# Expert stage regrouped into four-block loop trips with paired row transfers, and gather waits moved in the attention Pool program

A Trainium2 kernel in raw Bass, reviewed for correctness before it was run.

## The reference

~~~python
import numpy as np
import jax
import jax.numpy as jnp
def _softmax(x, axis=-1):
    return jax.nn.softmax(x, axis=axis)
def _gelu(x):
    return jax.nn.gelu(x, approximate=True)
def _silu(x):
    return jax.nn.silu(x)
def _sigmoid(x):
    return jax.nn.sigmoid(x)
def _layernorm(x, axis=-1, eps=1e-05):
    m = jnp.mean(x, axis=axis, keepdims=True)
    v = jnp.var(x, axis=axis, keepdims=True)
    return (x - m) / jnp.sqrt(v + eps)
def _scatter_add(tgt, idx, src, axis=0):
    return tgt.at[idx].add(src)
def _segment_sum(src, seg, n):
    return jax.ops.segment_sum(src, seg, n)
kernel_name = 'mk_prb_d1_jaxref_r8_b5f641'
def setup_inputs(seed: int=0):
    np.random.seed(seed)
    _w = jnp.asarray
    def _L0_attn_setup():
        import jax, jax.numpy as jnp
        import numpy as np
        H, HD, D = (16, 64, 128)
        SCALE = HD ** (-0.5)
        TEMP = 1.0
        EPS = 1e-05
        key = jax.random.key(seed)
        ks = jax.random.split(key, 10)
        B, N = (2, 256)
        lim = 1.0 / np.sqrt(D)
        def lin(k, out_d, in_d):
            k1, k2 = jax.random.split(k)
            W = jax.random.uniform(k1, (out_d, in_d), jnp.float32, -lim, lim)
            b = jax.random.uniform(k2, (out_d,), jnp.float32, -lim, lim)
            return (W, b)
        Wq, bq = lin(ks[0], H * HD, D)
        Wk, bk = lin(ks[1], H * HD, D)
        Wv, bv = lin(ks[2], H * HD, D)
        Wo, bo = lin(ks[3], D, H * HD)
        return {'x': jax.random.normal(ks[4], (B, N, D), jnp.float32), 'adaptive_scale': jnp.ones((H,), jnp.float32), 'Wq': Wq, 'bq': bq, 'Wk': Wk, 'bk': bk, 'Wv': Wv, 'bv': bv, 'Wo': Wo, 'bo': bo, 'gamma': jnp.ones((D,), jnp.float32), 'beta': jnp.zeros((D,), jnp.float32)}
    _L0_attn_in = _L0_attn_setup()
    def _L0_ffn_setup():
        import jax, jax.numpy as jnp
        import numpy as np
        B, S, D, H, E = (4, 256, 128, 512, 8)
        EPS = 1e-12
        def _wn(v, g):
            n = jnp.sqrt(jnp.sum(v * v, axis=-1, keepdims=True))
            return v / jnp.maximum(n, EPS) * g[:, None]
        key = jax.random.key(seed)
        ks = jax.random.split(key, 8)
        return {'x': jax.random.normal(ks[0], (B, S, D), dtype=jnp.float32), 'gate_v': jax.random.normal(ks[1], (E, D), dtype=jnp.float32), 'gate_g': jnp.ones((E,), dtype=jnp.float32), 'gate_b': jnp.zeros((E,), dtype=jnp.float32), 'w1_v': jax.random.normal(ks[2], (E, H, D), dtype=jnp.float32), 'w1_g': jnp.ones((E, H), dtype=jnp.float32), 'b1': jnp.zeros((E, H), dtype=jnp.float32), 'w2_v': jax.random.normal(ks[3], (E, D, H), dtype=jnp.float32), 'w2_g': jnp.ones((E, D), dtype=jnp.float32), 'b2': jnp.zeros((E, D), dtype=jnp.float32)}
    _L0_ffn_in = _L0_ffn_setup()
    _d = {'L0_attn_x': _L0_attn_in['x'], 'L0_attn_adaptive_scale': _L0_attn_in['adaptive_scale'], 'L0_attn_Wq': _L0_attn_in['Wq'], 'L0_attn_bq': _L0_attn_in['bq'], 'L0_attn_Wk': _L0_attn_in['Wk'], 'L0_attn_bk': _L0_attn_in['bk'], 'L0_attn_Wv': _L0_attn_in['Wv'], 'L0_attn_bv': _L0_attn_in['bv'], 'L0_attn_Wo': _L0_attn_in['Wo'], 'L0_attn_bo': _L0_attn_in['bo'], 'L0_attn_gamma': _L0_attn_in['gamma'], 'L0_attn_beta': _L0_attn_in['beta'], 'L0_ffn_gate_v': _L0_ffn_in['gate_v'], 'L0_ffn_gate_g': _L0_ffn_in['gate_g'], 'L0_ffn_gate_b': _L0_ffn_in['gate_b'], 'L0_ffn_w1_v': _L0_ffn_in['w1_v'], 'L0_ffn_w1_g': _L0_ffn_in['w1_g'], 'L0_ffn_b1': _L0_ffn_in['b1'], 'L0_ffn_w2_v': _L0_ffn_in['w2_v'], 'L0_ffn_w2_g': _L0_ffn_in['w2_g'], 'L0_ffn_b2': _L0_ffn_in['b2']}
    _x0 = _d['L0_attn_x']
    _d['L0_attn_x'] = jax.random.normal(jax.random.fold_in(jax.random.key(seed), 1), (8, 512, 128), dtype=_x0.dtype)
    del _x0
    return _d
def reference(L0_attn_x, L0_attn_adaptive_scale, L0_attn_Wq, L0_attn_bq, L0_attn_Wk, L0_attn_bk, L0_attn_Wv, L0_attn_bv, L0_attn_Wo, L0_attn_bo, L0_attn_gamma, L0_attn_beta, L0_ffn_gate_v, L0_ffn_gate_g, L0_ffn_gate_b, L0_ffn_w1_v, L0_ffn_w1_g, L0_ffn_b1, L0_ffn_w2_v, L0_ffn_w2_g, L0_ffn_b2):
    def _L0_attn_ref(x, adaptive_scale, Wq, bq, Wk, bk, Wv, bv, Wo, bo, gamma, beta):
        import jax, jax.numpy as jnp
        import numpy as np
        H, HD, D = (16, 64, 128)
        SCALE = HD ** (-0.5)
        TEMP = 1.0
        EPS = 1e-05
        B, N, _ = x.shape
        Q = (x @ Wq.T + bq).reshape(B, N, H, HD)
        K = (x @ Wk.T + bk).reshape(B, N, H, HD)
        V = (x @ Wv.T + bv).reshape(B, N, H, HD)
        scores = jnp.einsum('bnhd,bmhd->bhnm', Q, K)
        scores = scores * (SCALE * adaptive_scale)[None, :, None, None] / TEMP
        w = jax.nn.softmax(scores, axis=-1)
        attn = jnp.einsum('bhnm,bmhd->bnhd', w, V).reshape(B, N, H * HD)
        y = x + (attn @ Wo.T + bo)
        mu = jnp.mean(y, axis=-1, keepdims=True)
        var = jnp.var(y, axis=-1, keepdims=True)
        return (y - mu) / jnp.sqrt(var + EPS) * gamma + beta
    def _L0_ffn_ref(x, gate_v, gate_g, gate_b, w1_v, w1_g, b1, w2_v, w2_g, b2):
        import jax, jax.numpy as jnp
        import numpy as np
        B, S, D, H, E = (4, 256, 128, 512, 8)
        EPS = 1e-12
        def _wn(v, g):
            n = jnp.sqrt(jnp.sum(v * v, axis=-1, keepdims=True))
            return v / jnp.maximum(n, EPS) * g[:, None]
        b, s, d = x.shape
        xf = x.reshape(-1, d)
        gw = _wn(gate_v, gate_g)
        gates = jax.nn.softmax(xf @ gw.T + gate_b, axis=-1)
        top_k = min(2, E)
        _, top_idx = jax.lax.top_k(gates, top_k)
        out = jnp.zeros_like(xf)
        for i in range(E):
            mask = jnp.any(top_idx == i, axis=1).astype(xf.dtype)[:, None]
            xm = xf * mask
            W1 = _wn(w1_v[i], w1_g[i])
            h = xm @ W1.T + b1[i]
            h = h * jax.nn.sigmoid(h)
            W2 = _wn(w2_v[i], w2_g[i])
            out = out + mask * (h @ W2.T + b2[i])
        return out.reshape(b, s, d)
    x = L0_attn_x
    xn = _layernorm(x, axis=-1)
    x = x + _L0_attn_ref(xn, L0_attn_adaptive_scale, L0_attn_Wq, L0_attn_bq, L0_attn_Wk, L0_attn_bk, L0_attn_Wv, L0_attn_bv, L0_attn_Wo, L0_attn_bo, L0_attn_gamma, L0_attn_beta) + _L0_ffn_ref(xn, L0_ffn_gate_v, L0_ffn_gate_g, L0_ffn_gate_b, L0_ffn_w1_v, L0_ffn_w1_g, L0_ffn_b1, L0_ffn_w2_v, L0_ffn_w2_g, L0_ffn_b2)
    return x
_drawn_inputs = setup_inputs
def setup_inputs(seed=0):
    import zlib
    import numpy as np
    out = dict(_drawn_inputs(seed))
    spreads = {'L0_attn_adaptive_scale': (1.0, 0.6),
     'L0_attn_gamma': (1.0, 0.2),
     'L0_attn_beta': (0.0, 0.1),
     'L0_ffn_gate_g': (1.0, 0.2),
     'L0_ffn_gate_b': (0.0, 0.1),
     'L0_ffn_w1_g': (1.0, 0.2),
     'L0_ffn_b1': (0.0, 0.1),
     'L0_ffn_w2_g': (1.0, 0.2),
     'L0_ffn_b2': (0.0, 0.1)}
    factors = {'L0_attn_Wq': 3.48, 'L0_attn_bq': 8.0, 'L0_attn_Wk': 3.457, 'L0_attn_bk': 8.0}
    for name, (base, spread) in spreads.items():
        noise = np.random.default_rng([zlib.crc32(name.encode()), seed]).standard_normal(out[name].shape)
        drawn = base * np.exp(spread * noise) if base else spread * noise
        out[name] = jnp.asarray(drawn.astype(out[name].dtype))
    for name, factor in factors.items():
        out[name] = (out[name] * factor).astype(out[name].dtype)
    return out
~~~

## The kernel before

This version passed the check below.

Parts that the change does not touch are left out, as marked.

~~~python
from contextlib import ExitStack
import concourse.bass as bass
from concourse import mybir
F32 = mybir.dt.float32
F32R = mybir.dt.float32r
BF16 = mybir.dt.bfloat16
I32 = mybir.dt.int32
ALU = mybir.AluOpType
ACT = mybir.ActivationFunctionType
AX = mybir.AxisListType
P = 128
B, N, D = 8, 512, 128
H, HD = 16, 64
E, FH = 8, 512
QT = N // P
NPAIR = H // 2
PAIRS = B * NPAIR
UNITS = PAIRS * 2 * QT
HC = FH // P
SCALE = float(HD) ** -0.5
TILES = B * QT
BLOCKS = (2 * B * N + E * (P - 1)) // P
BLOCKS += BLOCKS % 2
LN_EPS = 1e-5
WN_EPS = 1e-12
QH, QL, KH, KL, VH, VL, WCOLS = 0, 128, 256, 512, 768, 896, 1024
def below(eng, sem, value):
    if not isinstance(value, int) or value > 0:
        eng.wait_ge(sem, value)
def make_identity(nc, ctx, name):
    ident = ctx.enter_context(nc.sbuf_tensor(name, [P, P], F32))
    cleared = ctx.enter_context(nc.semaphore(name + "_cleared"))
    with nc.Block() as block:
        @block.gpsimd
        def _(pool):
            pool.memset(ident[:], 0.0).then_inc(cleared, 1)
            pool.wait_ge(cleared, 1)
            pool.affine_select(out=ident[:], in_=ident[:], compare_op=ALU.not_equal, fill=1.0,
                               base=0, pattern=[[-1, P]], channel_multiplier=1)
    return ident
def prepare_attention(nc, a, t):
    with ExitStack() as ctx:
        def sb(name, shape, dt=F32):
            return ctx.enter_context(nc.sbuf_tensor(name, shape, dt))
        def sem(name):
            return ctx.enter_context(nc.semaphore(name))
        x_in = sb("x_in", [P, 2, QT, P])
# ... lines 48 to 58 left out
        xT_ps = ctx.enter_context(nc.psum_tensor("xT_ps", [P, 2, N], F32))
        wT_ps = ctx.enter_context(nc.psum_tensor("wT_ps", [P, 2, 4, P], F32))
# ... lines 61 to 68 left out
        xn_kept, zeroed, zero_ready = [sem("xn_kept0"), sem("xn_kept1")], sem("zeroed"), sem("zero_ready")
        zeros = sb("zeros", [P, BLOCKS // 8 * P])
        xT_done, wT_done = sem("xT_done"), sem("wT_done")
        x_high, w_high = sem("x_high"), sem("w_high")
        x_v = a["x"].rearrange("b (t p) d -> b p t d", p=P)
        steps = B
        assert steps == NPAIR
        with nc.Block() as block:
            @block.sync
            def _(sp):
# ... lines 79 to 81 left out
                for half in range(2):
                    rows = slice(half * HD, half * HD + HD)
                    sp.dma_start(q_scale[rows, :], a["adaptive_scale"].rearrange("(o r h) -> h o r", h=2, o=1)[half]
                                 .broadcast_to([HD, NPAIR]), allow_slow_non_contiguous=True).then_inc(once, 16)
                    for head in range(2):
                        sp.dma_start(b_in[rows, 1 + head, :], a["bk"].rearrange("(r h p) -> h p r", h=2, p=HD)[head],
                                     allow_slow_non_contiguous=True)\
                            .then_inc(once, 16)
                sp.dma_start(b_in[:, 0, :], a["bq"].rearrange("(r p) -> p r", p=P), allow_slow_non_contiguous=True).then_inc(once, 16)
                sp.wait_ge(zero_ready, 1)
                for part in range(8):
                    sp.dma_start(t.x_rows.rearrange("(g p r) d -> g p (r d)", g=8, p=P)[part], zeros[:]).then_inc(zeroed, 16)
                with sp.Fori(0, steps // 2) as it:
                    for k in range(2):
                        j = it * 2 + k
# ... lines 97 to 103 left out
            def _(dve):
# ... lines 105 to 111 left out
                dve.wait_ge(chain, 2)
                nc.vector.tensor_tensor(out_bias[:, 2:3], out_bias[:, 0:1], out_bias[:, 1:2], ALU.add).then_inc(chain, 1)
                nc.vector.tensor_scalar(q_scale[:], q_scale[:], SCALE, None, ALU.mult).then_inc(chain, 1)
                dve.wait_ge(chain, 4)
# ... lines 116 to 118 left out
                dve.wait_ge(chain, 7)
                with dve.Fori(0, steps // 2) as it:
                    for k in range(2):
                        j = it * 2 + k
# ... lines 123 to 171 left out
            def _(pe):
                pe.sem_inc(w_free, 2)
                pe.sem_inc(xn_free, 2)
                with pe.Fori(0, steps // 2) as it:
                    for k in range(2):
# ... lines 177 to 179 left out
                        for q in range(QT):
                            nc.tensor.transpose(xT_ps[:, k, q * P:q * P + P], xn[:, k, q], t.ident[:])\
                                .then_inc(xT_done, 1)
                        pe.wait_ge(xT_done, j * QT + QT)
                        pe.sem_inc(xn_free, 1)
                        pe.wait_ge(wq_scaled, j + 1)
                        pe.wait_ge(wT_free, j + 1)
                        for i in range(4):
                            nc.tensor.transpose(wT_ps[:, k, i], w_in[:, k, i], t.ident[:]).then_inc(wT_done, 1)
                        pe.wait_ge(wT_done, j * 4 + 4)
                        pe.sem_inc(w_free, 1)
            @block.scalar
            def _(act):
                act.sem_inc(xT_free, 2)
                act.sem_inc(wT_free, 2)
                with act.Fori(0, steps // 2) as it:
                    for k in range(2):
                        j = it * 2 + k
                        act.wait_ge(var_ready, j + 1)
                        nc.scalar.activation(rstd[:, k], mv[:, k, :, 1], ACT.Sqrt, bias=out_bias[:, 3:4]).then_inc(std_ready, 1)
                        act.wait_ge(xT_done, j * QT + QT)
                        nc.scalar.activation(t.xs[:, bass.ds(j * 2 * N, N)], xT_ps[:, k], ACT.Copy).then_inc(x_high, 1)
                        act.wait_ge(wT_done, j * 4 + 4)
# ... lines 203 to 215 left out
def attention(nc, t):
    with ExitStack() as ctx:
        def sb(name, shape, dt=F32):
            return ctx.enter_context(nc.sbuf_tensor(name, shape, dt))
        def psum(name, shape):
            return ctx.enter_context(nc.psum_tensor(name, shape, F32))
        def sem(name):
            return ctx.enter_context(nc.semaphore(name))
# ... lines 224 to 256 left out
        def valid(it, unit, low=0, high=UNITS):
            return not isinstance(it, int) or low <= 16 * it + unit < high
        def pair_ok(it, pair):
            return not isinstance(it, int) or 0 <= 2 * it + pair < PAIRS
        PE_TASKS = {0: ("q", 0, 1), 1: ("k", 0, 1), 3: ("k", 1, 1), 4: ("wo", 0, -1), 5: ("wo", 1, -1), 6: ("v", 0, 1)}
        ACT_TASKS = {1: ("q", 0, 1), 2: ("k", 0, 1), 3: ("q", 1, 1), 5: ("k", 1, 1), 7: ("v", 0, 1)}
        DVE_TASKS = {0: ("v", 0, 0), 2: ("q", 0, 1), 3: ("k", 0, 1), 4: ("q", 1, 1), 6: ("k", 1, 1), 7: ("wo", 0, -1)}
        POOL_TASKS = {3: ("k", 0, 1), 6: ("k", 1, 1)}
# ... lines 265 to 269 left out
        def pe_slot(pe, it, l):
# ... lines 271 to 300 left out
            if found:
# ... lines 302 to 305 left out
                if kind == "q":
                    pe.wait_ge(st_loaded[st], (it + pr // 2 + 1) * 48)
                    below(pe, y_added, pi - 2)
                    nc.tensor.matmul(qo_ps[:], w[:, QH:QH + P], xh, start=True, stop=False)
                    nc.tensor.matmul(qo_ps[:], w[:, QH:QH + P], xl, start=False, stop=False)
                    nc.tensor.matmul(qo_ps[:], w[:, QL:QL + P], xh, start=False, stop=True).then_inc(q_mm, 1)
                elif kind == "k":
                    if head == 0:
                        below(pe, v_low, pi)
                    else:
                        pe.wait_ge(k_copied, pi * 2 + 1)
                    hi = w[:, KH + head * P:KH + head * P + P]
# ... lines 318 to 321 left out
                elif kind == "v":
# ... lines 323 to 329 left out
                    last.then_inc(v_mm, 1)
                else:
                    pe.wait_ge(o_done, pi * 2 + head + 1)
                    if head == 0:
                        pe.wait_ge(wo_loaded[st], (it + pr // 2 + 1) * 16)
                        if pair_ok(it, pr + 2):
                            pe.wait_ge(q_low, pi * 2 + 6)
                        else:
                            pe.wait_ge(y_added, pi)
                    nc.tensor.matmul(qo_ps[:], wo_st[:, st, head * P:head * P + P], o_sb[:, head],
                                     start=head == 0, stop=head == 1).then_inc(wo_mm, 1)
        def act_slot(act, it, l):
            u = it * 16 + l
            if l % 4 == 0 and valid(it, l - 8):
                g = l // 4 - 2
                gi = it * 4 + g
# ... lines 346 to 362 left out
            if found:
                kind, head, pr, pi = found
                st = pr % 2
                if kind == "q":
                    rows = slice(head * HD, head * HD + HD)
                    act.wait_ge(q_mm, pi + 1)
                    below(act, s_done, pi * 8 - 8)
                    nc.scalar.activation(q_sb[rows, st * 2 + head], qo_ps[rows], ACT.Identity, bias=b_st[rows, st, 0:1])\
                        .then_inc(q_high, 1)
                elif kind == "k":
                    act.wait_ge(k_mm, pi * 2 + head + 1)
                    below(act, k_low, pi * 2 + head)
                    nc.scalar.activation(k_full[:], kv_ps[:], ACT.Identity, bias=b_st[:, st, 1 + head:2 + head])\
                        .then_inc(k_copied, 1)
                else:
                    act.wait_ge(v_mm, pi + 1)
                    below(act, pv_done, pi * 2 - 2)
                    nc.scalar.activation(v_sb[:, st, :, :, 0:HD].rearrange("p h c n -> p c h n"),
                                         kv_ps[:].rearrange("p (c h n) -> p c h n", c=QT, h=2), ACT.Copy).then_inc(v_high, 1)
        def dve_slot(dve, it, l):
# ... lines 383 to 388 left out
            if found:
                kind, head, pr, pi = found
                st = pr % 2
                if kind == "q":
                    rows, other = slice(head * HD, head * HD + HD), slice(HD - head * HD, P - head * HD)
                    dve.wait_ge(q_high, pi * 2 + head + 1)
                    nc.vector.scalar_tensor_tensor(q_sb[other, st * 2 + head], qo_ps[rows], b_st[rows, st, 0:1],
                                                   q_sb[rows, st * 2 + head], ALU.add, ALU.subtract).then_inc(q_low, 1)
                elif kind == "k":
                    dve.wait_ge(k_copied, pi * 2 + head + 1)
                    below(dve, s_done, pi * 8 - 8)
                    nc.vector.tensor_copy(kh_sb[:, st * 2 + head], k_full[:]).then_inc(k_high, 1)
                elif kind == "v":
                    dve.wait_ge(v_high, pi + 1)
                    nc.vector.tensor_tensor(v_sb[:, st, :, :, HD:P].rearrange("p h c n -> p c h n"),
                                            kv_ps[:].rearrange("p (c h n) -> p c h n", c=QT, h=2),
                                            v_sb[:, st, :, :, 0:HD].rearrange("p h c n -> p c h n"), ALU.subtract)\
                        .then_inc(v_low, 1)
                else:
                    dve.wait_ge(wo_mm, pi * 2 + 2)
                    below(dve, y_added, pi)
                    acc = t.yacc[:, bass.ds(pi // NPAIR * N, N)]
                    nc.vector.tensor_tensor(acc, qo_ps[:], acc, ALU.add).then_inc(y_added, 1)
            if valid(it, l + 3):
                dve.wait_ge(s_done, u + 4)
                m = (l + 3) % 8
                nc.vector.tensor_reduce(nmax[:, m:m + 1], s_ps[:, (l + 3) % 2], axis=AX.X, op=ALU.max, negate=True)\
                    .then_inc(max_done, 1)
            if valid(it, l):
                g, qt = l // 4, l % 4
                dve.wait_ge(ph_done, u + 1)
                sl = slice(qt * P, qt * P + P)
                nc.vector.tensor_tensor(ptl[:, g % 2, :, sl], t_ps[:, l % 2].rearrange("p (c q) -> p c q", c=QT),
                                        pth[:, g % 2, :, sl], ALU.subtract).then_inc(pl_done, 1)
        def pool_slot(pool, it, l):
            u = it * 16 + l
            if valid(it, l + 1):
                pool.wait_ge(inv_done, u + 2)
                m, pb = (l + 1) % 8, probs[:, (l + 1) % 4]
                nc.gpsimd.tensor_tensor(pb, pb, rinv[:, m:m + 1].broadcast_to([P, N]), ALU.mult).then_inc(norm_done, 1)
            if l % 8 == 4 and pair_ok(it, l // 8):
                st = l // 8 % 2
                i = it + l // 8 // 2
                pool.wait_ge(rows_loaded[st], i * 16 + 16)
                below(pool, picked_stored[st], i * 16)
                pool.indirect_dma_start(picked[:, st], None, t.y_rows, bass.IndirectOffsetOnAxis(ap=row_st[:, st], axis=0))\
                    .then_inc(picked_up[st], 16)
            found = task(it, l, POOL_TASKS)
            if found:
                kind, head, pr, pi = found
                pool.wait_ge(k_high, pi * 2 + head + 1)
                nc.gpsimd.tensor_tensor(kl_sb[:, pr % 2 * 2 + head], k_full[:], kh_sb[:, pr % 2 * 2 + head], ALU.subtract)\
                    .then_inc(k_low, 1)
        def engine_program(eng, slot):
            for l in range(-8, 16):
                slot(eng, 0, l)
            with eng.Fori(1, PAIRS // 2 - 1) as it:
                for l in range(16):
                    slot(eng, it, l)
            for l in range(16, 16 + 16 + 12):
                slot(eng, PAIRS // 2 - 2, l)
        with nc.Block() as block:
            @block.sync
            def _(sp):
                def stage(it, pr):
                    st, pi = pr % 2, it * 2 + pr
                    below(sp, v_mm, pi - 1)
                    below(sp, k_copied, pi * 2 - 2)
                    below(sp, q_low, pi * 2 - 2)
                    sp.dma_start(x_st[:, st].bitcast(F32), t.xs[:, bass.ds(pi // NPAIR * (2 * N), 2 * N)].bitcast(F32)).then_inc(st_loaded[st], 16)
                    sp.dma_start(w_st[:, st].bitcast(F32), t.wall[:, bass.ds(pi % NPAIR * WCOLS, WCOLS)].bitcast(F32)).then_inc(st_loaded[st], 16)
                    sp.dma_start(b_st[:, st], t.bias_all[:, bass.ds(pi % NPAIR, 1), :].rearrange("p o c -> p (o c)"))\
                        .then_inc(st_loaded[st], 16)
                def stage_wo(it, pr):
                    st, pi = pr % 2, it * 2 + pr
                    below(sp, wo_mm, pi * 2 - 2)
                    sp.dma_start(wo_st[:, st], t.wo_all[:, bass.ds(pi % NPAIR * (2 * P), 2 * P)]).then_inc(wo_loaded[st], 16)
                def fetch_rows(it, pr):
                    i = it + pr // 2
                    below(sp, picked_up[pr % 2], i * 16)
                    sp.dma_start(row_st[:, pr % 2], t.token_rows[:, pr % 2, bass.ds(i, 1)]).then_inc(rows_loaded[pr % 2], 16)
                def store_rows(it, pr):
                    i = it + pr // 2
                    sp.wait_ge(picked_up[pr % 2], i * 16 + 16)
                    sp.dma_start(t.picked[pr % 2, bass.ds(i * P, P), :], picked[:, pr % 2]).then_inc(picked_stored[pr % 2], 16)
                stage(0, 0)
                stage(0, 1)
                fetch_rows(0, 0)
                fetch_rows(0, 1)
                for pr in range(2):
# ... lines 479 to 481 left out
                    fetch_rows(0, pr + 2)
                with sp.Fori(1, PAIRS // 2 - 1) as it:
                    for pr in range(2):
                        stage_wo(it, pr)
# ... lines 486 to 488 left out
                for pr in range(2):
                    stage_wo(PAIRS // 2 - 1, pr)
                    store_rows(PAIRS // 2 - 1, pr)
                for s in picked_stored:
                    sp.wait_ge(s, PAIRS // 2 * 16)
            @block.tensor
# ... lines 495 to 505 left out
def finish(nc, a, t, out):
    with ExitStack() as ctx:
        def sb(name, shape, dt=F32):
            return ctx.enter_context(nc.sbuf_tensor("fin_" + name, shape, dt))
        def sem(name):
            return ctx.enter_context(nc.semaphore("fin_" + name))
# ... lines 512 to 515 left out
        rstd = sb("rstd", [P, 2, QT])
        stored = [sem("stored0"), sem("stored1")]
        yn = sb("yn", [P, 2, QT, P])
        picked = sb("picked", [P, 2, 2, N])
        out_sb = sb("out_sb", [P, 2, QT, P])
        gamma, beta, eps = sb("gamma", [P, P]), sb("beta", [P, P]), sb("eps", [P, 1])
        yT_ps = ctx.enter_context(nc.psum_tensor("fin_yT_ps", [P, 2, QT, P], F32))
# ... lines 523 to 528 left out
        with nc.Block() as block:
            @block.sync
            def _(sp):
                for dst, src in ((gamma, "gamma"), (beta, "beta")):
                    sp.dma_start(dst[:], a[src].rearrange("(o n) -> o n", o=1).broadcast_to([P, P])).then_inc(once, 16)
                with sp.Fori(0, B // 2) as it:
                    for k in range(2):
                        sp.wait_ge(block_done, it * 2 + k + 1)
                        sp.dma_start(x_in[:, k], x_v[bass.ds(it * 2 + k, 1)].rearrange("o p t d -> p (o t) d"))\
                            .then_inc(x_loaded[k], 16)
                        for which in range(2):
                            sp.dma_start(picked[:, k, which].rearrange("p (t d) -> p t d", d=P),
                                         t.picked[which].rearrange("(b t p) d -> b p t d", p=P, t=QT)[bass.ds(it * 2 + k, 1)]
                                         .rearrange("o p t d -> p (o t) d")).then_inc(x_loaded[k], 16)
                for s in stored:
                    sp.wait_ge(s, 16 + B // 2 * 16)
            @block.scalar
            def _(act):
                act.wait_ge(eps_set, 1)
                with act.Fori(0, B // 2) as it:
                    for k in range(2):
# ... lines 550 to 555 left out
                        act.dma_start(out_v[bass.ds(j, 1)].rearrange("o p t d -> p (o t) d"), out_sb[:, k])\
                            .then_inc(stored[k], 16)
            @block.tensor
            def _(pe):
# ... lines 560 to 566 left out
            def _(dve):
# ... lines 568 to 572 left out
                with dve.Fori(0, B // 2) as it:
                    for k in range(2):
# ... lines 575 to 597 left out
                        dve.wait_ge(chain, c0 + 2 * QT + 4)
                        nc.vector.tensor_tensor(yn[:, k], yn[:, k], x_in[:, k], ALU.add).then_inc(chain, 1)
                        dve.wait_ge(chain, c0 + 2 * QT + 5)
                        dve.wait_ge(experts_added, j + 1)
                        dve.wait_ge(stored[k], it * 16 + 16)
                        nc.vector.tensor_tensor(out_sb[:, k].rearrange("p t d -> p (t d)"), picked[:, k, 0],
                                                yn[:, k].rearrange("p t d -> p (t d)"), ALU.add).then_inc(block_done, 1)
            @block.gpsimd
            def _(pool):
# ... lines 607 to 611 left out
def route(nc, a, t):
    with ExitStack() as ctx:
        def sb(name, shape, dt=F32):
            return ctx.enter_context(nc.sbuf_tensor("rt_" + name, shape, dt))
        def sem(name):
            return ctx.enter_context(nc.semaphore("rt_" + name))
# ... lines 618 to 638 left out
        g_ps = ctx.enter_context(nc.psum_tensor("rt_g_ps", [P, 2, 512], F32))
        c_ps = ctx.enter_context(nc.psum_tensor("rt_c_ps", [P, 2, 512], F32))
        r_ps = ctx.enter_context(nc.psum_tensor("rt_r_ps", [P, P], F32))
# ... lines 642 to 645 left out
        with nc.Block() as block:
# ... lines 647 to 653 left out
            def _(pool):
# ... lines 655 to 661 left out
                pool.affine_select(out=earlier[:], in_=earlier[:], compare_op=ALU.is_gt, fill=0.0, base=0,
                                   pattern=[[1, P]], channel_multiplier=-1).then_inc(made, 1)
                pool.iota(steps_i[:], pattern=[[P, BLOCKS]], base=0, channel_multiplier=0).then_inc(made, 1)
            @block.scalar
            def _(act):
# ... lines 667 to 672 left out
            def _(pe):
                pe.wait_ge(gate_ready, 1)
                nc.tensor.transpose(r_ps[:], gate_in[:], t.ident[:]).then_inc(gateT_done, 1)
                pe.wait_ge(gate_ready, 2)
                for j in range(B):
# ... lines 678 to 765 left out
def prepare_experts(nc, a, t):
    R_G1, R_G2, ROWS = 0, E * HC, E * HC + E
    with ExitStack() as ctx:
        def sb(name, shape, dt=F32):
            return ctx.enter_context(nc.sbuf_tensor("wex_" + name, shape, dt))
        def sem(name):
            return ctx.enter_context(nc.semaphore("wex_" + name))
        rows = sb("rows", [P, P])
        cols = sb("cols", [P, ROWS])
        w_in = sb("w_in", [P, 2, 2 * HC, P])
# ... lines 776 to 779 left out
        wT_ps = ctx.enter_context(nc.psum_tensor("wex_wT_ps", [P, 2, 2, FH], F32))
        r_ps = ctx.enter_context(nc.psum_tensor("wex_r_ps", [P, P], F32))
# ... lines 782 to 785 left out
        with nc.Block() as block:
            @block.sync
            def _(sp):
                sp.wait_ge(rows_zero, 1)
                sp.dma_start(rows[R_G1:R_G2, :], a["w1_g"].rearrange("e (c p) -> (e c) p", p=P)).then_inc(once, 16)
                sp.dma_start(rows[R_G2:ROWS, :], a["w2_g"]).then_inc(once, 16)
                sp.dma_start(t.b1[:], a["b1"].rearrange("(o e) n -> o (e n)", o=1).broadcast_to([P, E * FH])).then_inc(once, 16)
                sp.dma_start(t.b2[:], a["b2"].rearrange("(o e) n -> o (e n)", o=1).broadcast_to([P, E * D])).then_inc(once, 16)
                with sp.Fori(0, E // 2) as it:
                    for k in range(2):
                        e = it * 2 + k
# ... lines 797 to 802 left out
            def _(pool):
                pool.memset(rows[:], 0.0).then_inc(rows_zero, 1)
                for i in range(TILES):
                    for which in range(2):
                        pool.indirect_dma_start(
                            t.x_rows, bass.IndirectOffsetOnAxis(ap=t.token_rows[:, which, i:i + 1], axis=0),
                            t.xn_rows[:, i * P:i * P + P], None).then_inc(sent, 16)
                pool.wait_ge(sent, 2 * TILES * 16)
            @block.vector
            def _(dve):
# ... lines 813 to 815 left out
                steps = 5
                with dve.Fori(0, E // 2) as it:
                    for k in range(2):
                        e = it * 2 + k
# ... lines 820 to 846 left out
            def _(pe):
                pe.wait_ge(once, 16 * 4)
                nc.tensor.transpose(r_ps[:], rows[:], t.ident[:]).then_inc(rowsT, 1)
                pe.sem_inc(wT_done, 2 * 2)
                with pe.Fori(0, E // 2) as it:
                    for k in range(2):
                        e = it * 2 + k
                        pe.wait_ge(wn_ready, e + 1)
                        pe.wait_ge(w_free, e + 1)
                        for half in range(2):
                            for c in range(HC):
                                last = nc.tensor.transpose(wT_ps[:, k, half, c * P:c * P + P], w_in[:, k, half * HC + c], t.ident[:])
                            last.then_inc(wT_done, 1)
            @block.scalar
            def _(act):
                act.sem_inc(w_free, 2)
                with act.Fori(0, E // 2) as it:
                    for k in range(2):
                        e = it * 2 + k
                        act.wait_ge(sq_ready, e + 1)
                        nc.scalar.activation(nrm[:], ss[:], ACT.Sqrt).then_inc(std_ready, 1)
                        act.wait_ge(wT_done, e * 2 + 6)
                        w0 = e * 2 * FH
                        nc.scalar.activation(t.w1[:, bass.ds(w0, FH)], wT_ps[:, k, 0], ACT.Copy).then_inc(high, 1)
                        w2 = t.w2[:, bass.ds(w0, 2 * FH)].rearrange("p (c h d) -> p c h d", h=2, d=D)
                        nc.scalar.activation(w2[:, :, 0], wT_ps[:, k, 1].rearrange("p (c d) -> p c d", d=D), ACT.Copy)\
                            .then_inc(high, 1)
def experts(nc, t):
    with ExitStack() as ctx:
        def sb(name, shape, dt=F32):
            return ctx.enter_context(nc.sbuf_tensor("exp_" + name, shape, dt))
        def psum(name, shape):
            return ctx.enter_context(nc.psum_tensor("exp_" + name, shape, F32))
        def sem(name):
            return ctx.enter_context(nc.semaphore("exp_" + name))
        x_blk = sb("x_blk", [P, 2, D])
        xT_h, xT_l = sb("xT_h", [P, 2, P], F32R), sb("xT_l", [P, 2, P], F32R)
        hid = sb("hid", [P, 2, FH])
        hT_h, hT_l = sb("hT_h", [P, 2, HC, P], F32R), sb("hT_l", [P, 2, HC, P], F32R)
        part, y_blk = sb("part", [P, 2, D]), sb("y_blk", [P, 2, D])
        x_ps, h_ps, t_ps, y_ps = psum("x_ps", [P, 2, 512]), psum("h_ps", [P, 2, FH]), psum("t_ps", [P, 2, FH]), psum("y_ps", [P, 2, 512])
        loaded, stored = [sem("loaded0"), sem("loaded1")], [sem("stored0"), sem("stored1")]
        xT_done, x_high, x_low = sem("xT_done"), sem("x_high"), sem("x_low")
        h_done, biased, silu_done = sem("h_done"), sem("biased"), sem("silu_done")
        hT_done, h_high, h_low = sem("hT_done"), sem("h_high"), sem("h_low")
        y_done, half_done, y_ready = sem("y_done"), sem("half_done"), sem("y_ready")
        def ok(it, k):
            return not isinstance(it, int) or 0 <= 2 * it + k < BLOCKS
        def expert_of(eng, it, k):
            b = it * 2 + k
            at = t.block_expert[0:1, b:b + 1] if isinstance(b, int) else t.block_expert[0:1, bass.ds(b, 1)]
            return eng.value_load(at, min_val=0, max_val=E - 1)
        def pe_step(pe, it, k):
            b = it * 2 + k
            if ok(it, k + 2):
                s = k % 2
                pe.wait_ge(loaded[s], (it + (k + 2) // 2) * 16 + 16)
                below(pe, x_low, b + 1)
                nc.tensor.transpose(x_ps[:, s, 0:P], x_blk[:, s], t.ident[:]).then_inc(xT_done, 1)
            if ok(it, k + 1):
                s = (k + 1) % 2
                w0 = expert_of(pe, it, k + 1) * (2 * FH)
                wh, wl = t.w1[:, bass.ds(w0, FH)], t.w1[:, bass.ds(w0 + FH, FH)]
                pe.wait_ge(x_low, b + 2)
                below(pe, biased, b)
                nc.tensor.matmul(h_ps[:, s], xT_h[:, s], wh, start=True, stop=False)
                nc.tensor.matmul(h_ps[:, s], xT_h[:, s], wl, start=False, stop=False)
                nc.tensor.matmul(h_ps[:, s], xT_l[:, s], wh, start=False, stop=True).then_inc(h_done, 1)
            if ok(it, k):
                s = k % 2
                pe.wait_ge(silu_done, b + 1)
                below(pe, h_low, b - 1)
                for c in range(HC):
                    last = nc.tensor.transpose(t_ps[:, s, c * P:c * P + P], hid[:, s, c * P:c * P + P], t.ident[:])
                last.then_inc(hT_done, 1)
            if ok(it, k - 1):
                s = (k - 1) % 2
                w0 = expert_of(pe, it, k - 1) * (2 * FH)
                pe.wait_ge(h_low, b)
                below(pe, y_ready, b - 2)
                for p_, hT in enumerate((hT_h, hT_l)):
                    for c in range(HC):
                        last = nc.tensor.matmul(y_ps[:, s, 0:2 * D], hT[:, s, c], t.w2[:, bass.ds(w0 + c * 2 * D, 2 * D)],
                                                start=p_ + c == 0, stop=p_ + c == HC)
                last.then_inc(y_done, 1)
        def act_step(act, it, k):
            b = it * 2 + k
            if ok(it, k + 2):
                s = k % 2
                act.wait_ge(xT_done, b + 3)
                below(act, h_done, b + 1)
                nc.scalar.activation(xT_h[:, s], x_ps[:, s, 0:P], ACT.Copy).then_inc(x_high, 1)
            if ok(it, k + 1):
                s = (k + 1) % 2
                act.wait_ge(biased, b + 2)
                nc.scalar.activation(hid[:, s], hid[:, s], ACT.Silu).then_inc(silu_done, 1)
            if ok(it, k):
                s = k % 2
                act.wait_ge(hT_done, b + 1)
                below(act, y_done, b - 1)
                nc.scalar.activation(hT_h[:, s], t_ps[:, s].rearrange("p (c n) -> p c n", c=HC), ACT.Copy).then_inc(h_high, 1)
        def dve_step(dve, it, k):
            b = it * 2 + k
            if ok(it, k + 2):
                s = k % 2
                dve.wait_ge(x_high, b + 3)
                nc.vector.tensor_tensor(xT_l[:, s], x_ps[:, s, 0:P], xT_h[:, s], ALU.subtract).then_inc(x_low, 1)
            if ok(it, k + 1):
                s = (k + 1) % 2
                e = expert_of(dve, it, k + 1)
                dve.wait_ge(h_done, b + 2)
                below(dve, hT_done, b)
                nc.vector.tensor_tensor(hid[:, s], h_ps[:, s], t.b1[:, bass.ds(e * FH, FH)], ALU.add).then_inc(biased, 1)
            if ok(it, k - 1):
                s = (k - 1) % 2
                e = expert_of(dve, it, k - 1)
                dve.wait_ge(y_done, b)
                nc.vector.tensor_tensor(part[:, s], y_ps[:, s, D:2 * D], t.b2[:, bass.ds(e * D, D)], ALU.add).then_inc(half_done, 1)
            if ok(it, k):
                s = k % 2
                dve.wait_ge(h_high, b + 1)
                nc.vector.tensor_tensor(hT_l[:, s], t_ps[:, s].rearrange("p (c n) -> p c n", c=HC), hT_h[:, s], ALU.subtract)\
                    .then_inc(h_low, 1)
            if ok(it, k - 1):
                s = (k - 1) % 2
                dve.wait_ge(half_done, b)
                below(dve, stored[s], (it + (k - 1) // 2) * 16)
                nc.vector.tensor_tensor(y_blk[:, s], y_ps[:, s, 0:D], part[:, s], ALU.add).then_inc(y_ready, 1)
        def sp_step(sp, it, k):
            b = it * 2 + k
            if ok(it, k + 2):
                below(sp, xT_done, b + 1)
                r0 = b * P + 2 * P
                rows = t.x_rows[r0:r0 + P, :] if isinstance(r0, int) else t.x_rows[bass.ds(r0, P), :]
                sp.dma_start(x_blk[:, k % 2], rows).then_inc(loaded[k % 2], 16)
            if ok(it, k - 1):
                sp.wait_ge(y_ready, b)
                r0 = b * P - P
                rows = t.y_rows[r0:r0 + P, :] if isinstance(r0, int) else t.y_rows[bass.ds(r0, P), :]
                sp.dma_start(rows, y_blk[:, (k - 1) % 2]).then_inc(stored[(k - 1) % 2], 16)
        def program(eng, step):
            for k in range(-2, 4):
                step(eng, 0, k)
            with eng.Fori(2, BLOCKS // 2 - 2) as it:
                for k in range(2):
                    step(eng, it, k)
            for k in range(4):
                step(eng, BLOCKS // 2 - 2, k)
            step(eng, BLOCKS // 2, 0)
        with nc.Block() as block:
            @block.sync
            def _(sp):
                program(sp, sp_step)
                for s in stored:
                    sp.wait_ge(s, BLOCKS // 2 * 16)
            @block.tensor
            def _(pe):
                program(pe, pe_step)
            @block.scalar
            def _(act):
                program(act, act_step)
            @block.vector
            def _(dve):
                program(dve, dve_step)
def build(nc, a, out):
    class Shared:
        pass
    t = Shared()
    t.x_rows = nc.dram_tensor("x_rows", [BLOCKS * P, D], F32).ap()
    t.y_rows = nc.dram_tensor("y_rows", [BLOCKS * P, D], F32).ap()
    t.picked = nc.dram_tensor("picked", [2, B * N, D], F32).ap()
    with ExitStack() as ctx:
        def sb(name, shape, dt=F32):
            return ctx.enter_context(nc.sbuf_tensor(name, shape, dt))
        t.xs = sb("xs", [P, B * 2 * N], F32R)
        t.yacc = sb("yacc", [P, B * N])
        t.token_rows = sb("token_rows", [P, 2, TILES], I32)
        t.ident = make_identity(nc, ctx, "ident")
        with ExitStack() as inner:
            def sbi(name, shape, dt=F32):
                return inner.enter_context(nc.sbuf_tensor(name, shape, dt))
# ... lines 1028 to 1030 left out
            with ExitStack() as deeper:
                def sbd(name, shape, dt=F32):
                    return deeper.enter_context(nc.sbuf_tensor(name, shape, dt))
                t.block_expert = sbd("block_expert", [P, BLOCKS], I32)
                t.xn_rows = sbd("xn_rows", [P, TILES * D])
                prepare_attention(nc, a, t)
                route(nc, a, t)
                t.w1 = sbd("w1", [P, E * 2 * FH], F32R)
                t.w2 = sbd("w2", [P, E * 2 * FH], F32R)
                t.b1, t.b2 = sbd("b1_all", [P, E * FH]), sbd("b2_all", [P, E * D])
                prepare_experts(nc, a, t)
                experts(nc, t)
            attention(nc, t)
        finish(nc, a, t, out)
_ATTN = ["x", "adaptive_scale", "Wq", "bq", "Wk", "bk", "Wv", "bv", "Wo", "bo", "gamma", "beta"]
_FFN = ["gate_v", "gate_g", "gate_b", "w1_v", "w1_g", "b1", "w2_v", "w2_g", "b2"]
def kernel(**inputs):
# ... lines 1048 to 1053 left out
    for prefix, names in (("L0_attn_", _ATTN), ("L0_ffn_", _FFN)):
        for name in names:
            v = _np.ascontiguousarray(inputs[prefix + name])
            arrays[f"in_{name}"] = v
            args[name] = nc.dram_tensor(f"in_{name}", v.shape, _mybir.dt.from_np(v.dtype), kind="ExternalInput").ap()
    out = nc.dram_tensor("out_0", (B, N, D), F32, kind="ExternalOutput").ap()
    build(nc, args, out)
    r = _run(nc, [arrays], core_ids=[0])
    return r.results[0]["out_0"]
~~~

## The change

The expert stage now moves token rows two blocks per DMA, so there are half as many, larger transfers. SP issues only the loads and runs ahead of the compute. ACT issues the stores, and `x_blk` and `y_blk` become four-slot rings. The loop body covers four blocks, which makes ring slots and semaphore parity static, and `part` shrinks to one buffer to pay for the larger rings. In attention, Pool meets the semaphores of its row gather before the normalisation of that slot, so the gather follows the normalisation without further waits.

~~~diff
--- before.py
+++ after.py
@@ -19,9 +19,9 @@
 HC = FH // P
 SCALE = float(HD) ** -0.5
 TILES = B * QT
 BLOCKS = (2 * B * N + E * (P - 1)) // P
-BLOCKS += BLOCKS % 2
+BLOCKS += -BLOCKS % 4
 LN_EPS = 1e-5
 WN_EPS = 1e-12
 QH, QL, KH, KL, VH, VL, WCOLS = 0, 128, 256, 512, 768, 896, 1024
 def below(eng, sem, value):
@@ -421,17 +421,18 @@
                 nc.vector.tensor_tensor(ptl[:, g % 2, :, sl], t_ps[:, l % 2].rearrange("p (c q) -> p c q", c=QT),
                                         pth[:, g % 2, :, sl], ALU.subtract).then_inc(pl_done, 1)
         def pool_slot(pool, it, l):
             u = it * 16 + l
+            fetch = l % 8 == 4 and pair_ok(it, l // 8)
+            if fetch:
+                st, i = l // 8 % 2, it + l // 8 // 2
+                pool.wait_ge(rows_loaded[st], i * 16 + 16)
+                below(pool, picked_stored[st], i * 16)
             if valid(it, l + 1):
                 pool.wait_ge(inv_done, u + 2)
                 m, pb = (l + 1) % 8, probs[:, (l + 1) % 4]
                 nc.gpsimd.tensor_tensor(pb, pb, rinv[:, m:m + 1].broadcast_to([P, N]), ALU.mult).then_inc(norm_done, 1)
-            if l % 8 == 4 and pair_ok(it, l // 8):
-                st = l // 8 % 2
-                i = it + l // 8 // 2
-                pool.wait_ge(rows_loaded[st], i * 16 + 16)
-                below(pool, picked_stored[st], i * 16)
+            if fetch:
                 pool.indirect_dma_start(picked[:, st], None, t.y_rows, bass.IndirectOffsetOnAxis(ap=row_st[:, st], axis=0))\
                     .then_inc(picked_up[st], 16)
             found = task(it, l, POOL_TASKS)
             if found:
@@ -878,32 +879,34 @@
         def psum(name, shape):
             return ctx.enter_context(nc.psum_tensor("exp_" + name, shape, F32))
         def sem(name):
             return ctx.enter_context(nc.semaphore("exp_" + name))
-        x_blk = sb("x_blk", [P, 2, D])
+        x_blk = sb("x_blk", [P, 4, D])
         xT_h, xT_l = sb("xT_h", [P, 2, P], F32R), sb("xT_l", [P, 2, P], F32R)
         hid = sb("hid", [P, 2, FH])
         hT_h, hT_l = sb("hT_h", [P, 2, HC, P], F32R), sb("hT_l", [P, 2, HC, P], F32R)
-        part, y_blk = sb("part", [P, 2, D]), sb("y_blk", [P, 2, D])
+        part, y_blk = sb("part", [P, D]), sb("y_blk", [P, 4, D])
         x_ps, h_ps, t_ps, y_ps = psum("x_ps", [P, 2, 512]), psum("h_ps", [P, 2, FH]), psum("t_ps", [P, 2, FH]), psum("y_ps", [P, 2, 512])
         loaded, stored = [sem("loaded0"), sem("loaded1")], [sem("stored0"), sem("stored1")]
         xT_done, x_high, x_low = sem("xT_done"), sem("x_high"), sem("x_low")
         h_done, biased, silu_done = sem("h_done"), sem("biased"), sem("silu_done")
         hT_done, h_high, h_low = sem("hT_done"), sem("h_high"), sem("h_low")
         y_done, half_done, y_ready = sem("y_done"), sem("half_done"), sem("y_ready")
         def ok(it, k):
-            return not isinstance(it, int) or 0 <= 2 * it + k < BLOCKS
+            return not isinstance(it, int) or 0 <= 4 * it + k < BLOCKS
         def expert_of(eng, it, k):
-            b = it * 2 + k
+            b = it * 4 + k
             at = t.block_expert[0:1, b:b + 1] if isinstance(b, int) else t.block_expert[0:1, bass.ds(b, 1)]
             return eng.value_load(at, min_val=0, max_val=E - 1)
         def pe_step(pe, it, k):
-            b = it * 2 + k
+            b = it * 4 + k
             if ok(it, k + 2):
                 s = k % 2
-                pe.wait_ge(loaded[s], (it + (k + 2) // 2) * 16 + 16)
+                if k % 2 == 0:
+                    pair = (k + 2) // 2
+                    pe.wait_ge(loaded[pair % 2], (it + pair // 2) * 16 + 16)
                 below(pe, x_low, b + 1)
-                nc.tensor.transpose(x_ps[:, s, 0:P], x_blk[:, s], t.ident[:]).then_inc(xT_done, 1)
+                nc.tensor.transpose(x_ps[:, s, 0:P], x_blk[:, (k + 2) % 4], t.ident[:]).then_inc(xT_done, 1)
             if ok(it, k + 1):
                 s = (k + 1) % 2
                 w0 = expert_of(pe, it, k + 1) * (2 * FH)
                 wh, wl = t.w1[:, bass.ds(w0, FH)], t.w1[:, bass.ds(w0 + FH, FH)]
@@ -929,9 +932,9 @@
                         last = nc.tensor.matmul(y_ps[:, s, 0:2 * D], hT[:, s, c], t.w2[:, bass.ds(w0 + c * 2 * D, 2 * D)],
                                                 start=p_ + c == 0, stop=p_ + c == HC)
                 last.then_inc(y_done, 1)
         def act_step(act, it, k):
-            b = it * 2 + k
+            b = it * 4 + k
             if ok(it, k + 2):
                 s = k % 2
                 act.wait_ge(xT_done, b + 3)
                 below(act, h_done, b + 1)
@@ -944,10 +947,15 @@
                 s = k % 2
                 act.wait_ge(hT_done, b + 1)
                 below(act, y_done, b - 1)
                 nc.scalar.activation(hT_h[:, s], t_ps[:, s].rearrange("p (c n) -> p c n", c=HC), ACT.Copy).then_inc(h_high, 1)
+            if k % 2 == 1 and ok(it, k - 2):
+                pair = (k - 3) // 2
+                act.wait_ge(y_ready, b - 1)
+                act.dma_start(rows_of(t.y_rows, it * 2 + pair), y_blk[:, pair % 2 * 2:pair % 2 * 2 + 2])\
+                    .then_inc(stored[pair % 2], 16)
         def dve_step(dve, it, k):
-            b = it * 2 + k
+            b = it * 4 + k
             if ok(it, k + 2):
                 s = k % 2
                 dve.wait_ge(x_high, b + 3)
                 nc.vector.tensor_tensor(xT_l[:, s], x_ps[:, s, 0:P], xT_h[:, s], ALU.subtract).then_inc(x_low, 1)
@@ -960,46 +968,48 @@
             if ok(it, k - 1):
                 s = (k - 1) % 2
                 e = expert_of(dve, it, k - 1)
                 dve.wait_ge(y_done, b)
-                nc.vector.tensor_tensor(part[:, s], y_ps[:, s, D:2 * D], t.b2[:, bass.ds(e * D, D)], ALU.add).then_inc(half_done, 1)
+                below(dve, y_ready, b - 1)
+                nc.vector.tensor_tensor(part[:], y_ps[:, s, D:2 * D], t.b2[:, bass.ds(e * D, D)], ALU.add).then_inc(half_done, 1)
             if ok(it, k):
                 s = k % 2
                 dve.wait_ge(h_high, b + 1)
                 nc.vector.tensor_tensor(hT_l[:, s], t_ps[:, s].rearrange("p (c n) -> p c n", c=HC), hT_h[:, s], ALU.subtract)\
                     .then_inc(h_low, 1)
             if ok(it, k - 1):
                 s = (k - 1) % 2
                 dve.wait_ge(half_done, b)
-                below(dve, stored[s], (it + (k - 1) // 2) * 16)
-                nc.vector.tensor_tensor(y_blk[:, s], y_ps[:, s, 0:D], part[:, s], ALU.add).then_inc(y_ready, 1)
-        def sp_step(sp, it, k):
-            b = it * 2 + k
-            if ok(it, k + 2):
-                below(sp, xT_done, b + 1)
-                r0 = b * P + 2 * P
-                rows = t.x_rows[r0:r0 + P, :] if isinstance(r0, int) else t.x_rows[bass.ds(r0, P), :]
-                sp.dma_start(x_blk[:, k % 2], rows).then_inc(loaded[k % 2], 16)
-            if ok(it, k - 1):
-                sp.wait_ge(y_ready, b)
-                r0 = b * P - P
-                rows = t.y_rows[r0:r0 + P, :] if isinstance(r0, int) else t.y_rows[bass.ds(r0, P), :]
-                sp.dma_start(rows, y_blk[:, (k - 1) % 2]).then_inc(stored[(k - 1) % 2], 16)
+                if k % 2 == 1:
+                    pair = (k - 1) // 2
+                    below(dve, stored[pair % 2], (it + pair // 2) * 16)
+                nc.vector.tensor_tensor(y_blk[:, (k - 1) % 4], y_ps[:, s, 0:D], part[:], ALU.add).then_inc(y_ready, 1)
+        def rows_of(rows, pair):
+            r0 = pair * 2 * P
+            part = rows[r0:r0 + 2 * P, :] if isinstance(r0, int) else rows[bass.ds(r0, 2 * P), :]
+            return part.rearrange("(c p) d -> p c d", p=P)
+        def load(sp, it, k):
+            pair = it * 2 + k
+            below(sp, xT_done, pair * 2 - 2)
+            sp.dma_start(x_blk[:, k % 2 * 2:k % 2 * 2 + 2], rows_of(t.x_rows, pair)).then_inc(loaded[k % 2], 16)
         def program(eng, step):
             for k in range(-2, 4):
                 step(eng, 0, k)
-            with eng.Fori(2, BLOCKS // 2 - 2) as it:
-                for k in range(2):
+            with eng.Fori(1, BLOCKS // 4 - 1) as it:
+                for k in range(4):
                     step(eng, it, k)
-            for k in range(4):
-                step(eng, BLOCKS // 2 - 2, k)
-            step(eng, BLOCKS // 2, 0)
+            for k in range(4 + 2):
+                step(eng, BLOCKS // 4 - 1, k)
         with nc.Block() as block:
             @block.sync
             def _(sp):
-                program(sp, sp_step)
+                for k in range(2):
+                    load(sp, 0, k)
+                with sp.Fori(1, BLOCKS // 4) as it:
+                    for k in range(2):
+                        load(sp, it, k)
                 for s in stored:
-                    sp.wait_ge(s, BLOCKS // 2 * 16)
+                    sp.wait_ge(s, BLOCKS // 4 * 16)
             @block.tensor
             def _(pe):
                 program(pe, pe_step)
             @block.scalar
~~~

## The check

The check is the build for the chip, then a run in the instruction-level simulator with its race detector on. The run must end, and the outputs must be finite and agree with the reference within bounds. The ways it can end:

A. it passes
B. a data race: two accesses to the same memory (SBUF, PSUM or DRAM) that nothing orders, a PSUM bank conflict among them
C. a semaphore race: a wait that different increments can meet, or an increment or clear that is not ordered with a wait and can change what the wait sees
D. deadlock or hang: instructions wait on each other for ever, whether the build finds the cycle, the simulator stops, or the run times out
E. NaN or inf turns up in an output or on the way
F. wrong values: finite, but they differ from the reference by more than the check allows
G. a read of memory that was never written or still holds another tile's data, or an access out of bounds
H. the build refuses the kernel: no space, an operand or instruction that the hardware rules do not allow, or a check of the builder such as low-precision accumulation
I. the chip stops the program with an error

## The review, before the run

**Trip counts.** (8192 + 1016) // 128 is 71, and `-71 % 4` is 1, so `BLOCKS` is 72 as before. The zero fill and the routing therefore keep their sizes. The program covers b = -2..3, then `Fori(1, 17)` gives b = 4..67, and the tail `range(4 + 2)` at it = 17 gives 68..73. Inside the loop `ok` is always true. b+2 reaches at most 69 and b-2 is at least 2, so no step runs out of range.

**x_blk.** SP load p waits `below(sp, xT_done, pair * 2 - 2)`, which means blocks 0..2p-3 are transposed. Those include pair p-2, the last user of the slots. PE waits at even k for `loaded[pair % 2]` at `(it + pair // 2) * 16 + 16`. For k = -2, 0, 2 this is loaded[0]≥16, loaded[1]≥16(it+1) and loaded[0]≥16(it+2), each the count of the pair needed. Odd k reads the second half of a pair PE has already waited for. Slot `(k + 2) % 4` equals the block number mod 4. Each semaphore has only one load in flight.

**y_blk.** DVE writes slot `(k - 1) % 4`. At k = 1 and 3, the first block of a pair, it waits for `stored[pair % 2]` at 16·it, so the store of the pair two earlier has landed. The even k that follows is behind that wait on the same engine. ACT stores at odd k. k = 1 takes global pair 2it-1 from slots 2..3 after y_ready ≥ 4it, and k = 3 takes pair 2it from slots 0..1 after y_ready ≥ 4it+2. At it = 17, k = 5 it takes pair 35 after y_ready ≥ 72. Each semaphore receives 18 increments of 16, and SP waits for `BLOCKS // 4 * 16` = 288 before the block ends.

**part.** With one buffer, the write for block b-1 waits `below(dve, y_ready, b - 1)`, so the add that read block b-2's value is complete. The add itself still waits on `half_done`.

**PSUM.** x_ps, h_ps, t_ps and y_ps keep two banks each and their old waits. `below(pe, y_ready, b - 2)` still covers both DVE reads of a y_ps slot.

**Deadlock from stores on ACT.** ACT step b ends by waiting for y_ready ≥ b-1, which DVE raises in step b-1. That DVE step needs ACT only up to step b-1 (x_high, h_high) and PE step b-1, and its `stored` wait refers to a store issued at least two ACT steps earlier. There is no cycle.

**Pool slot.** The gather for pair g needs the fetch that SP issues in its pair g-2 round and the store of pair g-2. The visible waits of that round concern tasks of pairs up to g-2 and the gather at slot 8(g-2)+4. None depends on normalising unit 8g+5, so waiting earlier is safe. `row_st` and `picked` keep the same protection.

**Shapes.** `rows_of` gives [128, 2, 128] on both sides with a contiguous last dimension. The last load ends at row 8960 + 256 = 9216, which is the size of `x_rows`. A dynamic slice followed by `rearrange` already appears in `finish` and `prepare_experts`. The local `part` in `rows_of` does not touch the outer one. The arithmetic is unchanged.

**Space, the place that deserves the least trust.** Bytes per partition:
- `xs`, `w1`, `w2` and the inferred `wall` come to 131072.
- `yacc`, `xn_rows` and `b1` come to 49152.
- `wo_all` is 8192 if four bytes wide, and `b2` is 4096.
- The small tables are about 1152.
- The expert buffers are 2048+2048+4096+8192+512+2048 = 18944.

The total is about 212608. The Trainium skill's SBUF page gives about 208 KiB usable on trn2, which is 212992. That leaves roughly 384 bytes. A two-slot `part` would have overflowed, so the shrink matches this budget. Three allocation lines are hidden, and small builder constants could eat the slack. The longer loop body also holds more `value_load` registers.

Chances: A 86%, B 3%, C 1%, D 2%, E 0.5%, F 1%, G 0.5%, H 5.5%, I 0.5%.

Forecast: A

## The result

The version passed the check.

## An earlier try

An earlier version of this change failed with a data race:

~~~text
RaceCondition: Single-core race (core 0)
WRITE(exp_part) without proper synchronization with prior op READ(exp_part) which is DVE instruction #321, but this WRITE is only synchronized with DVE instructions through #320.
Prior Instruction I-2652 : DVE TensorTensor wait:S[exp_half_done]>=1 out=[dt.float32@exp_y_blk_set:[[512, 128], [1, 128]]] in=[dt.float32@exp_y_ps_set:[[1024, 128], [1, 128]], dt.float32@exp_part_set:[[128, 128], [1, 128]]] op=AluOpType.add  update:S[exp_y_ready]++1
Current Instruction I-2683 : DVE TensorTensor out=[dt.float32@exp_part_set:[[128, 128], [1, 128]]] in=[dt.float32@exp_y_ps_set+640:[[1024, 128], [1, 128]], dt.float32@b2_all_set:R[DVE_tmp_2688][[1024, 128], [1, 128]]] op=AluOpType.add  update:S[exp_half_done]++1
~~~

From that version to this one:

~~~diff
--- before.py
+++ after.py
@@ -416,27 +416,28 @@
                     .then_inc(max_done, 1)
             if valid(it, l):
                 g, qt = l // 4, l % 4
                 dve.wait_ge(ph_done, u + 1)
                 sl = slice(qt * P, qt * P + P)
                 nc.vector.tensor_tensor(ptl[:, g % 2, :, sl], t_ps[:, l % 2].rearrange("p (c q) -> p c q", c=QT),
                                         pth[:, g % 2, :, sl], ALU.subtract).then_inc(pl_done, 1)
         def pool_slot(pool, it, l):
             u = it * 16 + l
+            fetch = l % 8 == 4 and pair_ok(it, l // 8)
+            if fetch:
+                st, i = l // 8 % 2, it + l // 8 // 2
+                pool.wait_ge(rows_loaded[st], i * 16 + 16)
+                below(pool, picked_stored[st], i * 16)
             if valid(it, l + 1):
                 pool.wait_ge(inv_done, u + 2)
                 m, pb = (l + 1) % 8, probs[:, (l + 1) % 4]
                 nc.gpsimd.tensor_tensor(pb, pb, rinv[:, m:m + 1].broadcast_to([P, N]), ALU.mult).then_inc(norm_done, 1)
-            if l % 8 == 4 and pair_ok(it, l // 8):
-                st = l // 8 % 2
-                i = it + l // 8 // 2
-                pool.wait_ge(rows_loaded[st], i * 16 + 16)
-                below(pool, picked_stored[st], i * 16)
+            if fetch:
                 pool.indirect_dma_start(picked[:, st], None, t.y_rows, bass.IndirectOffsetOnAxis(ap=row_st[:, st], axis=0))\
                     .then_inc(picked_up[st], 16)
             found = task(it, l, POOL_TASKS)
             if found:
                 kind, head, pr, pi = found
                 pool.wait_ge(k_high, pi * 2 + head + 1)
                 nc.gpsimd.tensor_tensor(kl_sb[:, pr % 2 * 2 + head], k_full[:], kh_sb[:, pr % 2 * 2 + head], ALU.subtract)\
                     .then_inc(k_low, 1)
         def engine_program(eng, slot):
@@ -962,18 +963,19 @@
                 s = (k + 1) % 2
                 e = expert_of(dve, it, k + 1)
                 dve.wait_ge(h_done, b + 2)
                 below(dve, hT_done, b)
                 nc.vector.tensor_tensor(hid[:, s], h_ps[:, s], t.b1[:, bass.ds(e * FH, FH)], ALU.add).then_inc(biased, 1)
             if ok(it, k - 1):
                 s = (k - 1) % 2
                 e = expert_of(dve, it, k - 1)
                 dve.wait_ge(y_done, b)
+                below(dve, y_ready, b - 1)
                 nc.vector.tensor_tensor(part[:], y_ps[:, s, D:2 * D], t.b2[:, bass.ds(e * D, D)], ALU.add).then_inc(half_done, 1)
             if ok(it, k):
                 s = k % 2
                 dve.wait_ge(h_high, b + 1)
                 nc.vector.tensor_tensor(hT_l[:, s], t_ps[:, s].rearrange("p (c n) -> p c n", c=HC), hT_h[:, s], ALU.subtract)\
                     .then_inc(h_low, 1)
             if ok(it, k - 1):
                 s = (k - 1) % 2
                 dve.wait_ge(half_done, b)
~~~

## Which parts matter

Each of these was run through the same check:

- the change without its part at lines 900 to 933 (from `b = it * 2 + k`) of the kernel before: deadlocked ("DeadlockException: Deadlock detected! / simulate(): machine quiescent with 6 timeline(s) still parked — deadlock: /   core 0 I-1503: parked on SemWait { wait: SyncWait { sync_type: semaphore, id: 151, ant_name: Some("exp_loaded1"), wait_mode: sem_ge_imm, wait_value: Some(32), wait_reg: None }, receive_overhead_ns: 12 }")
- the change without its part at lines 948 to 964 (from `def dve_step(dve, it, k):`) of the kernel before: was refused by the build ("AssertionError: tensor_tensor free size mismatch: AP[0] has 1 elements per partition, AP[1] has 128 elements per partition /   line 1012, in experts: @block.vector /   line 1014, in _: program(dve, dve_step)")

## Why

**`part` with one buffer is the place an earlier try broke.** DVE adds `b2` into `part` for block b-1, and reads it back two DVE instructions later in `y_blk`. The next step's write must follow that read. In the earlier try the last wait before the write was `dve.wait_ge(y_done, b)`; the waits earlier in the same step reach no further into DVE's past.

That wait reaches DVE's past through PE. PE raises `y_done` to b after `pe.wait_ge(h_low, b)`, which covers DVE's `hT_l` subtraction of step b-1, and after `below(pe, y_ready, b - 2)`, which covers adds only through block b-3. The add for block b-2 comes directly after that subtraction in `dve_step`. The order therefore stops one instruction short, which fits the tool text: "only synchronized with DVE instructions through #320" while the read "is DVE instruction #321".

With two slots the add through block b-3 was enough, because that was the last reader of the slot. `below(dve, y_ready, b - 1)` now covers the add for block b-2. At b = 2 it asks for 1, the increment made by the add that the tool names, which waits on `exp_half_done` ≥ 1.

**Load counts.** SP's `load` raises `loaded[k % 2]` once per pair and waits `below(sp, xT_done, pair * 2 - 2)`. The new PE wait asks for one increment per pair, at even k only.

The run without the part at lines 900 to 933 keeps the old per-block wait. In the prologue, it = 0, so the old and new `b` agree. At k = 1 PE asks `loaded[1]` for 32 before its fourth transpose. The second increment of that semaphore comes from pair 3, and SP holds that load until `xT_done` is 4. PE has made three transposes, and the fourth stands behind its own wait. That matches "parked on SemWait" on `exp_loaded1` with value 32.

**`x_blk` slots.** Load of pair p waits for blocks 0..2p-3, so pair p-2, which used the same two slots, has been read. Waiting one pair less could overwrite rows not yet transposed (not run).

**`y_blk` and `stored`.** From the third pair on, DVE waits for `stored[pair % 2]` at the first block of each pair, and the second block follows it on the same engine. ACT stores after `act.wait_ge(y_ready, b - 1)`, which covers both blocks of the pair. Each semaphore gets 18 increments of 16, and SP waits for `BLOCKS // 4 * 16` = 288. A smaller count would let the expert block end before its last stores had landed (not run).

**Trips.** `BLOCKS` is 72, a multiple of 4. The prologue runs steps -2..3, the loop 4..67 and the tail 68..73, so every block passes every stage once.

**Shape.** The run without lines 948 to 964 was refused because `part[:, s]` on a two-dimensional tile leaves one element per partition. It shows that the use of `part` must change with its allocation. The refusal came before any simulation, so it tests nothing about the `b` line or the ACT store in that same part.

**Not settled.** The step from the earlier try to this version also moved the Pool waits. The earlier try did not have that move and stopped in the expert stage, which runs before `attention`, so no run isolates the moved Pool waits; only the pass of the whole kernel covers them. The build accepted the space, but how many bytes remain is not shown. No timing is shown.

## On a chip

The pass gives no timing, so whether paired transfers and the earlier Pool waits pay on a chip is open; nothing shown measures it. The Vector engine page of the Trainium skill reports stale same-engine reads after writes when no semaphore stands between, which supports keeping explicit waits, but it does not measure the write-after-read case that `part` poses.

## The review in hindsight

The forecast was right. The step that decided it was the one on `part`: "With one buffer, the write for block b-1 waits `below(dve, y_ready, b - 1)`, so the add that read block b-2's value is complete." That is the exact ordering the earlier try lacked. The load-count step, "each the count of the pair needed", also holds, and the run with the old PE wait shows what the wrong count does.

One flaw is of ranking. The review gave `part` two sentences and called space the least trustworthy place. It did not ask what the path through PE already ordered, so it did not show that the added line is what closes the gap of one instruction. Its space total rests partly on sizes it marked as inferred; the accepted build agrees with the conclusion but does not confirm the figure of 384 bytes.

## What to carry to other kernels

When a ring shrinks by a slot, recompute how far every inherited wait reaches: an order that came indirectly through another engine may have covered exactly the old depth. Program order on one engine did not satisfy the race detector here; the write was given a wait on the reader's own increment, and that version passed. When transfers are grouped, the consumer's wait counts must be regrouped with them, or the consumer may ask for an increment whose producer is waiting for the consumer, as in the run with the old PE wait.
